# A change to a kernel

A Trainium2 kernel in Tile for eight cores. Each change is traced through the code before it is run; then its result is given, and at the end why.

## The inputs

From the reference program:

~~~python
kernel_name = 'mk_macaron_d1_jaxref_r4_bfeb35'
_drawn_inputs = setup_float32
def setup_float32(seed: int=0):
    np.random.seed(seed)
    _w = jnp.asarray
    def _L0_attn_setup():
        import jax, jax.numpy as jnp
        import numpy as np
        B, S, D = (4, 1024, 256)
        H = 16
        HD = D // H
        def feature_map(x):
            return jnp.exp(-jnp.square(x) * 0.5)
        key = jax.random.key(0)
        ks = jax.random.split(key, 9)
        s = 1.0 / np.sqrt(D)
        return {'x': jax.random.normal(ks[0], (B, S, D), dtype=jnp.float32), 'Wq': jax.random.normal(ks[1], (D, D), dtype=jnp.float32) * s, 'bq': jax.random.normal(ks[2], (D,), dtype=jnp.float32) * s, 'Wk': jax.random.normal(ks[3], (D, D), dtype=jnp.float32) * s, 'bk': jax.random.normal(ks[4], (D,), dtype=jnp.float32) * s, 'Wv': jax.random.normal(ks[5], (D, D), dtype=jnp.float32) * s, 'bv': jax.random.normal(ks[6], (D,), dtype=jnp.float32) * s, 'Wo': jax.random.normal(ks[7], (D, D), dtype=jnp.float32) * s, 'bo': jax.random.normal(ks[8], (D,), dtype=jnp.float32) * s}
    _L0_attn_in = _L0_attn_setup()
    def _L0_ffn_setup():
        import jax, jax.numpy as jnp
        import numpy as np
        CAPACITY_FACTOR = 1.25
        key = jax.random.key(0)
        k1, k2, k3, k4 = jax.random.split(key, 4)
        B, T, D, F, E = (4, 1024, 256, 1024, 8)
        s = 0.02
        return {'x': jax.random.normal(k1, (B, T, D), dtype=jnp.float32), 'wg': jax.random.normal(k2, (D, E), dtype=jnp.float32) * s, 'W1': jax.random.normal(k3, (E, D, F), dtype=jnp.float32) * s, 'b1': jnp.zeros((E, F), dtype=jnp.float32), 'W2': jax.random.normal(k4, (E, F, D), dtype=jnp.float32) * s, 'b2': jnp.zeros((E, D), dtype=jnp.float32)}
    _L0_ffn_in = _L0_ffn_setup()
    _d = {'L0_attn_x': _L0_attn_in['x'], 'L0_attn_Wq': _L0_attn_in['Wq'], 'L0_attn_bq': _L0_attn_in['bq'], 'L0_attn_Wk': _L0_attn_in['Wk'], 'L0_attn_bk': _L0_attn_in['bk'], 'L0_attn_Wv': _L0_attn_in['Wv'], 'L0_attn_bv': _L0_attn_in['bv'], 'L0_attn_Wo': _L0_attn_in['Wo'], 'L0_attn_bo': _L0_attn_in['bo'], 'L0_ffn_wg': _L0_ffn_in['wg'], 'L0_ffn_W1': _L0_ffn_in['W1'], 'L0_ffn_b1': _L0_ffn_in['b1'], 'L0_ffn_W2': _L0_ffn_in['W2'], 'L0_ffn_b2': _L0_ffn_in['b2']}
    _x0 = _d['L0_attn_x']
    _d['L0_attn_x'] = jax.random.normal(jax.random.fold_in(jax.random.key(0), 1), (8, 512, 256), dtype=_x0.dtype)
    del _x0
    return _d
def setup_float32(seed=0):
    import zlib
    import numpy as np
    out = dict(_drawn_inputs(seed))
    spreads = {'L0_ffn_b1': (0.0, 0.8), 'L0_ffn_b2': (0.0, 0.776)}
    factors = {'L0_attn_bq': 5.461,
     'L0_attn_bk': 5.699,
     'L0_attn_bo': 7.665,
     'L0_ffn_wg': 3.876,
     'L0_ffn_W1': 5.173,
     'L0_ffn_W2': 4.786}
    for name, (base, spread) in spreads.items():
        noise = np.random.default_rng([zlib.crc32(name.encode()), seed]).standard_normal(out[name].shape)
        drawn = base * np.exp(spread * noise) if base else spread * noise
        out[name] = jnp.asarray(drawn.astype(out[name].dtype))
    for name, factor in factors.items():
        out[name] = (out[name] * factor).astype(out[name].dtype)
    return out
def setup_inputs():
    return {k: jnp.asarray(v).astype(jnp.bfloat16) for k, v in setup_float32(0).items()}
~~~

## The kernel

This version passes the check below. Parts that the changes do not touch are left out, as marked.

~~~python
from concourse import bass, mybir
from concourse.replica_groups import get_dma_mask_from_physical, logical_to_physical_core_id
from concourse.libnrt import PhysicalAddress
F32 = mybir.dt.float32
BF = mybir.dt.bfloat16
FP = mybir.dt.float16
I32 = mybir.dt.int32
ACT = mybir.ActivationFunctionType
ALU = mybir.AluOpType
AX = mybir.AxisListType
ENG = mybir.EngineType
E, D, F, T, NT, CAP = 8, 256, 1024, 512, 4, 641
W = 512
NB = 3
WF = 160
WG = 256
ORDER = [1, 2, 3, 4, 5, 6, 7, 0]
GROUP = [list(range(8))]
def input_shard_spec():
    return {"L0_attn_x": (("core_a", "core_b", "hbm"), None, None)}
def kernel(tc, ins, outs):
    nc = tc.nc
    x = ins["L0_attn_x"]
    out = outs[0]
    PE, SC, V, G = nc.tensor, nc.scalar, nc.vector, nc.gpsimd
    with (
        tc.sbuf_pool(name="const", bufs=1) as cp,
        tc.sbuf_pool(name="wk", bufs=1) as wk,
        tc.sbuf_pool(name="hp", bufs=2) as hp,
        tc.manual_schedule(engines={ENG.PE, ENG.Activation, ENG.DVE, ENG.Pool}),
    ):
        psum = {}
        def open_psum(name):
            psum["cm"] = tc.psum_pool(name=name, bufs=1)
            psum["pool"] = psum["cm"].__enter__()
        def close_psum():
            psum["cm"].__exit__(None, None, None)
        def bank(shape, dt, name):
            return psum["pool"].tile(shape, dt, name=name, tag="b", bufs=8)
        def bank2(name, tag="b"):
            return psum["pool"].tile([128, W], F32, name=name, tag=tag, bufs=2)
        def bank_pair(name):
            return psum["pool"].tile([128, 2, W], F32, name=name, tag="p", bufs=2)
        def fbank(name):
            return bank([128, W], F32, name)
        open_psum("ps1")
        x_sb = wk.tile([128, NT, D], BF, name="x_sb", tag="x_sb")
        xin = x[0].rearrange("(t p) d -> p t d", p=128)
        nc.sync.dma_start(out=x_sb[:, 0:2, :], in_=xin[:, 0:2, :])
        SC.dma_start(out=x_sb[:, 2:4, :], in_=xin[:, 2:4, :])
        wg_sb = cp.tile([128, 2, E], BF, name="wg_sb")
        SC.dma_start(out=wg_sb[:], in_=ins["L0_ffn_wg"].rearrange("(p k) e -> p k e", k=2))
        rows = cp.tile([128, 128], BF, name="rows")
        V.memset(rows[64:128, :], 0.0)
        rows2 = cp.tile([8, D], BF, name="rows2")
        ones2 = cp.tile([128, D], FP, name="ones2")
        V.memset(ones2[:], 1.0)
        ones = ones2[:, 0:128]
        brow = cp.tile([128, 4, D], BF, name="brow")
        V.memset(brow[:].rearrange("p a b -> p (a b)").bitcast(F32), 0.0)
        w1_sb = [cp.tile([128, 2, F], BF, name=f"w1_{e}") for e in range(E)]
        w2_sb = [cp.tile([128, 8, D], BF, name=f"w2_{e}") for e in range(E)]
        wa = {n: cp.tile([128, 2, D], BF, name="wa_" + n) for n in "qkvo"}
        def load_w1(e):
            src = ins["L0_ffn_W1"][e].rearrange("(p k) f -> p k f", k=2)
            for k in range(2):
                nc.sync.dma_start(out=w1_sb[e][:, k, :], in_=src[:, k, :])
        def load_w2(e):
            src = ins["L0_ffn_W2"][e].rearrange("(f p) d -> p f d", p=128)
            for k in range(2):
                nc.sync.dma_start(out=w2_sb[e][:, 4 * k : 4 * k + 4, :], in_=src[:, 4 * k : 4 * k + 4, :])
        load_w1(ORDER[0])
        for j in range(E):
# ... lines 74 to 86 left out
        cm0 = cp.tile([128, D], BF, name="cm0")
        V.memset(cm0[:], -1.0 / D)
        eps = cp.tile([128, 1], F32, name="eps")
        V.memset(eps[:], 1e-5)
        idf = cp.tile([128, 128], FP, name="idf")
        G.affine_select(out=idf[:], in_=ones, pattern=[[-1, 128]], compare_op=ALU.is_equal,
                        fill=0.0, base=0, channel_multiplier=1)
        desc = cp.tile([128, 1, E], F32, name="desc")
        G.iota(desc[:, 0, :], pattern=[[-1, E]], base=E, channel_multiplier=0, allow_small_or_imprecise_dtypes=True)
        tri = cp.tile([128, 128], FP, name="tri")
        G.affine_select(out=tri[:], in_=ones, pattern=[[1, 128]], compare_op=ALU.is_gt,
                        fill=0.0, base=0, channel_multiplier=-1)
        base_f = cp.tile([128, 1, E], F32, name="base_f")
        G.iota(base_f[:, 0, :], pattern=[[W, E]], base=-2048 - W, channel_multiplier=0, allow_small_or_imprecise_dtypes=True)
        G.memset(base_f[:, 0, 0:1], (E - 1) * W - 2048.0)
        cmat = cp.tile([128, 2, D + 2], BF, name="cmat")
# ... lines 103 to 106 left out
        iota = cp.tile([128, E, W], FP, name="iota")
        G.iota(iota[:, :, 0:WF], pattern=[[W, E], [1, WF]], base=-2048, channel_multiplier=0,
               allow_small_or_imprecise_dtypes=True)
        tri8 = cp.tile([128, 8, 8], F32, name="tri8")
        G.affine_select(out=tri8[:], in_=ones2[:, 0:64].rearrange("p (a b) -> p a b", b=8),
                        pattern=[[1, 8], [-1, 8]], compare_op=ALU.is_gt, fill=0.0, base=0, channel_multiplier=0)
        ysta = wk.tile([128, E, 2, W], BF, name="ysta")
        G.memset(ysta[:].bitcast(F32), 0.0)
        idb = cp.tile([128, 128], BF, name="idb")
        V.tensor_copy(out=idb[:], in_=idf[:])
        yc = wk.tile([128, 2, 2 * W], BF, name="yc")
# ... lines 118 to 121 left out
        def bc(ap, shape):
            return ap.to_broadcast(shape)
        def rsqrt(dst, var, scale):
            SC.activation(out=dst, in_=var, func=ACT.Ln, bias=eps[:], scale=scale)
            SC.activation(out=dst, in_=dst, func=ACT.Exp, scale=-0.5)
        SH = [128, NT, E]
        def keep_warm(n, a):
            for i in range(n):
                PE.matmul(a, lhsT=idf[:], rhs=ones2[:], start=True, stop=True, skip_group_check=True)
        def route(lg, rstd, L):
            R = {}
            mx = wk.tile([128, NT, 1], F32, name=f"mx{L}")
            V.tensor_reduce(out=mx[:, :, 0], in_=lg, axis=AX.X, op=ALU.max)
            eq = wk.tile(SH, F32, name=f"eq{L}")
            V.tensor_tensor(out=eq[:], in0=lg, in1=bc(mx[:], SH), op=ALU.is_ge)
            V.tensor_tensor(out=eq[:], in0=eq[:], in1=bc(desc[:], SH), op=ALU.mult)
            m2 = wk.tile([128, NT, 1], F32, name=f"m2{L}")
            V.tensor_reduce(out=m2[:, :, 0], in_=eq[:], axis=AX.X, op=ALU.max)
            oh = wk.tile(SH, FP, name=f"oh{L}")
            V.tensor_tensor(out=oh[:], in0=bc(desc[:], SH), in1=bc(m2[:], SH), op=ALU.is_equal)
            step = wk.tile(SH, FP, name=f"step{L}")
# ... lines 143 to 150 left out
            if L == 2:
                upto = wk.tile(SH, FP, name="upto")
# ... lines 153 to 162 left out
            if L == 2:
                lc = wk.tile(SH, F32, name=f"lc{L}")
                V.tensor_tensor(out=lc[:], in0=lg, in1=bc(mx[:], SH), op=ALU.subtract)
                V.tensor_tensor(out=lc[:], in0=lc[:], in1=bc(rstd[:].unsqueeze(2), SH), op=ALU.mult)
                cnt = wk.tile([1, E], I32, name=f"cnt{L}")
                V.tensor_scalar(out=cnt[:], in0=pr[0:1, 0, :], scalar1=1.0, scalar2=None, op0=ALU.max)
                ohs = wk.tile(SH, F32, name=f"ohs{L}")
                V.tensor_tensor(out=ohs[:], in0=pr[:, 1 : 1 + NT, :], in1=oh[:], op=ALU.mult)
                xw = wk.tile([1, 1], I32, name=f"xw{L}")
                V.tensor_reduce(out=xw[:], in_=pr[0:1, 0, :], axis=AX.X, op=ALU.max)
                slot = wk.tile([128, NT], F32, name=f"slot{L}")
# ... lines 174 to 176 left out
            obase = wk.tile(SH, F32, name=f"obase{L}")
            V.tensor_tensor(out=obase[:], in0=oh[:], in1=bc(base_f[:], SH), op=ALU.mult)
            ob = wk.tile([128, NT], F32, name=f"ob{L}")
            V.tensor_reduce(out=ob[:], in_=obase[:], axis=AX.X, op=ALU.add)
            lc = wk.tile(SH, F32, name=f"lc{L}")
            V.tensor_tensor(out=lc[:], in0=lg, in1=bc(mx[:], SH), op=ALU.subtract)
            cnt = wk.tile([1, E], I32, name=f"cnt{L}")
            V.tensor_scalar(out=cnt[:], in0=pr[0:1, 0, :], scalar1=1.0, scalar2=None, op0=ALU.max)
            ohs = wk.tile(SH, F32, name=f"ohs{L}")
            V.tensor_tensor(out=ohs[:], in0=pr[:, 1 : 1 + NT, :], in1=oh[:], op=ALU.mult)
            xw = wk.tile([1, 1], I32, name=f"xw{L}")
            V.tensor_reduce(out=xw[:], in_=pr[0:1, 0, :], axis=AX.X, op=ALU.max)
            rk = wk.tile([128, NT], F32, name=f"rk{L}")
            V.tensor_reduce(out=rk[:], in_=ohs[:], axis=AX.X, op=ALU.add)
            slot = wk.tile([128, NT], F32, name=f"slot{L}")
            sti = wk.tile([1, E], I32, name=f"sti{L}")
            ts = wk.tile([128, 2, E], F32, name=f"ts{L}")
# ... lines 194 to 200 left out
        def starts2(R):
            ts = wk.tile([128, 2, E], F32, name="ts2")
            V.tensor_copy(out=ts[:, 0, :], in_=R["pr"][:, 0, :])
            V.tensor_copy(out=ts[:, 1, :], in_=R["pst"][:, 0, :])
            R["ts"] = ts
        def start_regs(R):
            ts = R["ts"]
            sti = wk.tile([1, 2, E], I32, name="sti2")
            V.tensor_copy(out=sti[:, 0, :], in_=ts[0:1, 1, :])
            V.tensor_scalar(out=sti[:, 1, :], in0=ts[0:1, 1, :], scalar1=ts[0:1, 0, E - 1 : E], scalar2=None, op0=ALU.add)
            R["sti"] = sti
        def load_counts(R, eng):
            _, vals = nc.values_load_multi_w_load_instructions(
                R["cnt"][:], engines=[eng], min_val=1, max_val=T,
                skip_runtime_bounds_check_because="a count of 512 one-hot rows, raised to at least 1")
            return vals
        def shapes(R, eng, nm, L):
            vals = load_counts(R, {"pe": ENG.PE, "act": ENG.Activation, "dve": ENG.DVE}[nm])
            for h in range(2):
                g = range(4 * h, 4 * h + 4)
                eng.move_shape([sreg[nm][i] for i in g], [[(1, vals[i])] for i in g])
                if nm == "pe" and L == 2:
                    eng.move_shape([sreg[nm][8 + i] for i in g], [[(0, vals[i])] for i in g])
                if nm == "act":
                    eng.move_shape([sreg[nm][8 + i] for i in g], [[(1, vals[i]), (W, NB)] for i in g])
                    if L == 2:
                        eng.move_shape([sreg[nm][16 + i] for i in g], [[(1, vals[i]), (W, 2)] for i in g])
        def softmax_terms(R, L):
            R["ex"] = wk.tile(SH, F32, name=f"ex{L}")
            SC.activation(out=R["ex"][:], in_=R["lc"][:], func=ACT.Exp)
            SC.preload_act_table(ACT.Gelu)
        def ptiles(L):
            return [(wk.tile([128, 5, W], BF, name=f"Pa{L}_{t}", tag=f"Pa{t}"),
                     wk.tile([128, 3, W], BF, name=f"Pb{L}_{t}", tag=f"Pb{t}")) for t in range(NT)]
        def pslice(P, t, es):
            return P[t][0][:, es, :] if es.stop <= 5 else P[t][1][:, es.start - 5 : es.stop - 5, :]
        def onehot(R, P, scale, es, ts=range(NT), eng=V):
            for t in ts:
                kw = dict(scalar2=scale[:, t : t + 1], op1=ALU.mult) if scale is not None else dict(scalar2=None)
                eng.tensor_scalar(out=pslice(P, t, es)[:, :, 0:WF], in0=iota[:, es, 0:WF],
                                scalar1=R["slot"][:, t : t + 1], op0=ALU.is_equal, **kw)
        def largest(R):
            _, (nmax,) = nc.values_load_multi_w_load_instructions(
                R["xw"][:], engines=[ENG.Pool], min_val=0, max_val=T,
                skip_runtime_bounds_check_because="the largest count of 512 one-hot rows")
            R["nmax"] = nmax
        def onehot_rest(R, P, scale):
            largest(R)
            nmax = R["nmax"]
            for lo, hi in ((WF, WG), (WG, W)):
                with tc.If(nmax > lo):
                    G.iota(iota[:, :, lo:hi], pattern=[[W, E], [1, hi - lo]], base=lo - 2048, channel_multiplier=0,
                           allow_small_or_imprecise_dtypes=True)
                    for t in range(NT):
                        kw = dict(scalar2=scale[:, t : t + 1], op1=ALU.mult) if scale is not None else dict(scalar2=None)
                        for es in (slice(0, 5), slice(5, 8)):
                            G.tensor_scalar(out=pslice(P, t, es)[:, :, lo:hi], in0=iota[:, es, lo:hi],
                                            scalar1=R["slot"][:, t : t + 1], op0=ALU.is_equal, **kw)
        def counts(R, L):
# ... lines 260 to 273 left out
            allc = wk.tile([128, 8, E], F32, name=f"allc{L}")
# ... lines 275 to 280 left out
        def capacity(R, L):
            mc = wk.tile([128, 8, E], F32, name=f"mc{L}")
            G.tensor_tensor(out=mc[:], in0=R["allc"][:], in1=bc(mask8[:], [128, 8, E]), op=ALU.mult)
            for n in (4, 2, 1):
                G.tensor_tensor(out=mc[:, 0:n, :], in0=mc[:, 0:n, :], in1=mc[:, n : 2 * n, :], op=ALU.add)
            if L == 2:
                G.tensor_tensor(out=mc[:, 0:1, :], in0=mc[:, 0:1, :], in1=R["ts"][:, 1:2, :], op=ALU.subtract)
            sc2 = wk.tile(SH, F32, name=f"sc2{L}")
            G.tensor_tensor(out=sc2[:], in0=R["oh"][:], in1=bc(mc[:, 0:1, :], SH), op=ALU.mult)
            for n in (4, 2, 1):
                G.tensor_tensor(out=sc2[:, :, 0:n], in0=sc2[:, :, 0:n], in1=sc2[:, :, n : 2 * n], op=ALU.add)
            gr = wk.tile([128, NT], F32, name=f"gr{L}")
            G.tensor_tensor(out=gr[:], in0=sc2[:, :, 0], in1=R["rk"][:], op=ALU.add)
            G.tensor_scalar(out=gr[:], in0=gr[:], scalar1=float(CAP), scalar2=0.5, op0=ALU.is_lt, op1=ALU.mult)
            cw = wk.tile([128, NT, 1], FP if L == 1 else F32, name=f"cw{L}")
            G.tensor_tensor(out=cw[:, :, 0], in0=R["sm"][:], in1=gr[:], op=ALU.mult)
            R["cw"] = cw
        def softmax_sum(R, L):
            comp = wk.tile([128, NT, 1], FP, name=f"comp{L}")
            if L == 2:
                cs = wk.tile([128, NT], F32, name="cs")
                V.tensor_scalar(out=cs[:], in0=R["slot"][:], scalar1=R["ts"][:, 0, E - 1 : E], scalar2=None, op0=ALU.add)
                wrap = wk.tile([128, NT], F32, name="wrap")
                V.tensor_scalar(out=wrap[:], in0=cs[:], scalar1=float(T), scalar2=-float(T), op0=ALU.is_ge, op1=ALU.mult)
                V.tensor_tensor(out=comp[:, :, 0], in0=cs[:], in1=wrap[:], op=ALU.add)
                R["comp"] = comp
                return
            sc1 = wk.tile(SH, F32, name=f"sc1{L}")
            V.tensor_tensor(out=sc1[:], in0=R["oh"][:], in1=bc(R["ts"][:, 1:2, :], SH), op=ALU.mult)
            cr = wk.tile([128, NT], F32, name=f"cr{L}")
            V.tensor_reduce(out=cr[:], in_=sc1[:], axis=AX.X, op=ALU.add)
            V.tensor_tensor(out=comp[:, :, 0], in0=cr[:], in1=R["rk"][:], op=ALU.add)
            R["comp"] = comp
            softmax_norm(R, L)
        def softmax_norm(R, L):
            sm = wk.tile([128, NT], F32, name=f"sm{L}")
            V.tensor_reduce(out=sm[:], in_=R["ex"][:], axis=AX.X, op=ALU.add)
            V.reciprocal(out=sm[:], in_=sm[:])
            R["sm"] = sm
        def row_of(col, name):
            pc = fbank("p" + name)[:] if name[-1] != "2" else bank2("p" + name)[:]
            for t in range(NT):
                PE.matmul(pc[:, t * 128 : (t + 1) * 128], lhsT=col[:, t, :].to_broadcast([128, 128]), rhs=idf[:],
                          start=True, stop=True, skip_group_check=True)
            r = wk.tile([128, T], FP, name=name, tag=name[:-1])
            SC.copy(out=r[:], in_=pc)
            return r
        def comp_rows(R, L):
            R["cb"] = row_of(R["comp"], f"compb{L}")
            R["PT"] = wk.tile([128, NT, T], FP, name="PT", tag="PT")
        def match(R, eng, cs):
            for c in cs:
                eng.tensor_scalar(out=R["PT"][:, c, :], in0=R["cb"][:], scalar1=pcol[:, c : c + 1], scalar2=None,
                                  op0=ALU.is_equal)
        def cw_rows(R, L):
            R["cwb"] = row_of(R["cw"], f"cwb{L}")
        def weigh(R, cs):
            for c in cs:
                V.tensor_tensor(out=R["PT"][:, c, :], in0=R["PT"][:, c, :], in1=R["cwb"][:], op=ALU.mult)
        def experts(R, P, scale, xl, L, hooks):
            spe, sdv = sreg["pe"], sreg["dve"]
            sac, sac4 = sreg["act"][0:8], sreg["act"][8:16]
            xg, h, psx, psy = {}, {}, {}, {}
            hook = lambda *key: hooks.get(key, lambda: None)()
            def gather_mm(j):
                e = ORDER[j]
                for k in range(2):
                    psx[e, k] = fbank(f"psx{L}_{e}_{k}")
                    for t in range(NT):
                        PE.matmul(psx[e, k][:].shape_from_register(spe[e]), lhsT=xl(t, k),
                                  rhs=pslice(P, t, slice(j, j + 1))[:, 0, :].shape_from_register(spe[e]), start=(t == 0), stop=(t == NT - 1))
            def gather_ev(j):
                e = ORDER[j]
                xg[e] = hp.tile([128, 2, W], BF, name=f"xg{L}_{e}", tag="xg", bufs=3)
                for k in range(2):
                    V.tensor_copy(out=xg[e][:, k, :].shape_from_register(sdv[e]),
                                  in_=psx[e, k][:].shape_from_register(sdv[e]))
            def up(j, pr_):
                e = ORDER[j]
                if e not in h:
                    h[e] = hp.tile([128, 8, W], BF, name=f"h{L}_{e}", tag="h")
                    h[e, 1] = hp.tile([128, NB, W], FP, name=f"hb{L}_{e}", tag="hb")
                for f in (2 * pr_, 2 * pr_ + 1):
                    ps = fbank(f"psh{L}_{e}_{f}")
                    for k in range(2):
                        PE.matmul(ps[:].shape_from_register(spe[e]), lhsT=w1_sb[e][:, k, f * 128 : (f + 1) * 128],
                                  rhs=xg[e][:, k, :].shape_from_register(spe[e]), start=(k == 0), stop=(k == 1))
                    if f < NB:
                        V.tensor_scalar(out=h[e, 1][:, f, :].shape_from_register(sdv[e]),
                                        in0=ps[:].shape_from_register(sdv[e]), scalar1=b1c(e, f), scalar2=None,
                                        op0=ALU.add)
                    else:
                        SC.activation(out=h[e][:, f, :].shape_from_register(sac[e]),
                                      in_=ps[:].shape_from_register(sac[e]), func=ACT.Gelu, bias=b1c(e, f))
            def up_last(j):
                e = ORDER[j]
                SC.activation(out=h[e][:, 0:NB, :].shape_from_register(sac4[e]),
                              in_=h[e, 1][:].shape_from_register(sac4[e]), func=ACT.Gelu)
            def down(j, f):
                e = ORDER[j]
                if f == FO[0]:
                    psy[e] = [fbank(f"psy{L}_{e}_{k}") for k in range(2)]
                for k in range(2):
                    PE.matmul(psy[e][k][:].shape_from_register(spe[e]), lhsT=w2_sb[e][:, f, k::2],
                              rhs=h[e][:, f, :].shape_from_register(spe[e]), start=(f == FO[0]), stop=(f == FO[-1]))
            def down_ev(j):
                e = ORDER[j]
                last = j == E - 1
                for k in range(2):
                    dst = yc[:, k, 0:W] if last else ysta[:, e, k, :]
                    if last and k == 1:
                        SC.activation(out=dst.shape_from_register(sac[e]), in_=psy[e][k][:].shape_from_register(sac[e]),
                                      func=ACT.Identity, bias=b2c(e, k))
                    else:
                        V.tensor_scalar(out=dst.shape_from_register(sdv[e]), in0=psy[e][k][:].shape_from_register(sdv[e]),
                                        scalar1=b2c(e, k), scalar2=None, op0=ALU.add)
                if not last:
                    G.tensor_copy(out=yc[:, :, bass.ds(R["start"][e], WF)], in_=ysta[:, e, :, 0:WF])
                if j == E - 2:
                    with tc.If(R["nmax"] > WF):
                        for u in ORDER[:-1]:
                            G.tensor_copy(out=yc[:, :, bass.ds(R["start"][u], W)], in_=ysta[:, u, :, :])
            FO = [3, 0, 1, 2, 4, 5, 6, 7]
            PO = [0, 2, 1, 3]
# ... lines 405 to 421 left out
            for e in range(E):
                if e + 1 < E:
                    for p in PO:
                        up(e + 1, p)
                    up_last(e + 1)
                if e + 2 == E:
                    SC.preload_act_table_set("natural_log_exp_and_others")
                if 1 < e < E - 1:
                    keep_warm(4, bank([128, D], F32, f"warme{e}")[:])
                for f in FO:
                    down(e, f)
                if e + 3 < E:
# ... lines 434 to 439 left out
        def experts2(R, xl, hooks):
            spe, sdv, sac = sreg["pe"], sreg["dve"], sreg["act"]
            h, psy, pair = {}, {}, {}
            hook = lambda *key: hooks.get(key, lambda: None)()
            P = [wk.tile([128, T], BF, name=f"P2_{t}", tag=f"Pa{t}") for t in range(NT)]
            xg = [wk.tile([128, 2, W], BF, name=f"xg2_{e}", tag=f"Pb{e}") if e < NT else
                  hp.tile([128, 2, W], BF, name=f"xg2_{e}", tag="xg", bufs=3) if e < E - 1 else
                  wk.tile([128, 2, W], BF, name=f"xg2_{e}", tag="x_sb") for e in range(E)]
            def up(e, f):
                if e not in h:
                    h[e] = hp.tile([128, 8, W], BF, name=f"h2_{e}", tag="h")
                    h[e, 1] = hp.tile([128, NB, W], FP, name=f"hb2_{e}", tag="hb")
                if f >= 4:
                    if f % 2 == 0:
                        pair[e] = bank_pair(f"psp2_{e}_{f}")
                    ps = pair[e][:, f % 2, :]
                    PE.matmul(ps.shape_from_register(spe[e]), lhsT=rows[:],
                              rhs=idb[:, 8 * e + f : 8 * e + f + 1].to_broadcast([128, W]).shape_from_register(spe[8 + e]),
                              start=True, stop=False)
                else:
                    ps = bank2(f"psh2_{e}_{f}")[:]
                for k in range(2):
                    PE.matmul(ps.shape_from_register(spe[e]), lhsT=w1_sb[e][:, k, f * 128 : (f + 1) * 128],
                              rhs=xg[e][:, k, :].shape_from_register(spe[e]), start=(k == 0 and f < 4), stop=(k == 1))
                if f >= 4:
                    if f % 2:
                        SC.activation(out=h[e][:, f - 1 : f + 1, :].shape_from_register(sac[16 + e]),
                                      in_=pair[e][:].shape_from_register(sac[16 + e]), func=ACT.Gelu)
                elif f < NB:
                    V.tensor_scalar(out=h[e, 1][:, f, :].shape_from_register(sdv[e]),
                                    in0=ps.shape_from_register(sdv[e]), scalar1=b1c(e, f), scalar2=None, op0=ALU.add)
                else:
                    SC.activation(out=h[e][:, f, :].shape_from_register(sac[e]),
                                  in_=ps.shape_from_register(sac[e]), func=ACT.Gelu, bias=b1c(e, f))
            def up_last(e):
                SC.activation(out=h[e][:, 0:NB, :].shape_from_register(sac[8 + e]),
                              in_=h[e, 1][:].shape_from_register(sac[8 + e]), func=ACT.Gelu)
            def down(e, f):
                if f == FO[0]:
                    psy[e] = [bank2(f"psy2_{e}_{k}", "y" if e < E - 1 else "b") for k in range(2)]
                for k in range(2):
                    PE.matmul(psy[e][k][:].shape_from_register(spe[e]), lhsT=w2_sb[e][:, f, k::2],
                              rhs=h[e][:, f, :].shape_from_register(spe[e]), start=(f == FO[0]), stop=(f == FO[-1]))
            def down_ev(e):
                last = e == E - 1
                for k in range(2):
                    dst = (yc[:, k, 0:W] if last else ysta[:, e, k, :])
                    if last and k == 1:
                        SC.activation(out=dst.shape_from_register(sac[e]), in_=psy[e][k][:].shape_from_register(sac[e]),
                                      func=ACT.Identity, bias=b2c(e, k))
                    else:
                        V.tensor_scalar(out=dst.shape_from_register(sdv[e]),
                                        in0=psy[e][k][:].shape_from_register(sdv[e]), scalar1=b2c(e, k),
                                        scalar2=None, op0=ALU.add)
                if e < E - 2:
                    G.tensor_copy(out=yc[:, :, bass.ds(R["out"][e], WF)], in_=ysta[:, e, :, 0:WF])
                elif e == E - 2:
                    for k in range(2):
                        V.tensor_copy(out=yc[:, k, bass.ds(R["vout"], WF)], in_=ysta[:, e, k, 0:WF])
                    with tc.If(R["vmax"] > WF):
                        V.tensor_copy(out=yc[:, :, bass.ds(R["vout"], W)], in_=ysta[:, e, :, :])
                if e == E - 3:
                    with tc.If(R["nmax"] > WF):
                        for u in range(E - 2):
                            G.tensor_copy(out=yc[:, :, bass.ds(R["out"][u], W)], in_=ysta[:, u, :, :])
            UO = [4, 5, 0, 1, 6, 7, 2, 3]
            FO = [4, 5, 6, 7, 3, 0, 1, 2]
            starts2(R)
            for t in range(NT):
                V.tensor_scalar(out=P[t][:], in0=iota[:, 4, :], scalar1=R["slot"][:, t : t + 1],
# ... lines 510 to 512 left out
            open_psum("ps2")
            psx = [bank2(f"psx{k}", "y") for k in range(2)]
            for t in range(NT):
                for k in range(2):
                    PE.matmul(psx[k][:], lhsT=xl(t, k), rhs=P[t][:], start=(t == 0), stop=(t == NT - 1))
            shapes(R, V, "dve", 2)
            V.tensor_tensor(out=mean2[:], in0=mean2[:], in1=x3c[:, :, D : D + 1], op=ALU.add)
            for t in range(NT):
                uncentre(t)
            V.tensor_copy(out=xg[0][:, 0, :].shape_from_register(sdv[0]), in_=psx[0][:].shape_from_register(sdv[0]))
            SC.activation(out=xg[0][:, 1, :].shape_from_register(sac[0]), in_=psx[1][:].shape_from_register(sac[0]),
                          func=ACT.Identity)
            V.tensor_copy(out=xgc[:, 0, 0:T], in_=psx[0][:])
            SC.copy(out=xgc[:, 1, 0:T], in_=psx[1][:])
            counts(R, 2)
            with tc.If(R["nmax"] > WF):
                for e in range(1, E):
                    G.tensor_copy(out=xg[e][:, :, WF:W], in_=xgc[:, :, bass.ds(R["start"][e] + WF, W - WF)])
            for e in range(1, E):
                G.tensor_copy(out=xg[e][:, :, 0:WF], in_=xgc[:, :, bass.ds(R["start"][e], WF)])
            for f in UO:
                up(0, f)
            up_last(0)
            hook("first")
            for e in range(E):
                ups = [lambda f=f: up(e + 1, f) for f in UO] if e + 1 < E else []
                downs = [lambda f=f: down(e, f) for f in FO]
                order = "uuuuu" + "du" * 3 + "ddddd" if e else "dddd" + "uuuu" + "ud" * 4
                for c in order:
                    if c == "d":
                        downs.pop(0)()
                    elif ups:
                        ups.pop(0)()
                    if len(ups) == 2 and c == "u":
                        hook(e)
                if e + 1 < E:
                    up_last(e + 1)
                if e > 2:
                    keep_warm(1 if e < E - 1 else 3, bank2(f"warme2{e}")[:, 0:D])
                down_ev(e)
        pidv = nc.partition_id([ENG.SP, ENG.Activation])
        xT = wk.tile([128, 2, T], BF, name="xT")
        pst = [bank([128, T], BF, f"pst{k}") for k in range(2)]
        for k in range(2):
            for t in range(NT):
                PE.transpose(out=pst[k][:, t * 128 : (t + 1) * 128], in_=x_sb[:, t, k::2], identity=idb[:])
        st1 = wk.tile([128, NT, 6], F32, name="st1")
        mv1 = wk.tile([128, NT, 2], F32, name="mv1")
        for t in range(2):
            V.bn_stats(out=st1[:, t, :], in_=x_sb[:, t, :])
        V.tensor_copy(out=xT[:, 0, :], in_=pst[0][:])
        SC.copy(out=xT[:, 1, :], in_=pst[1][:])
        psl = bank([128, 2 * NT, E], F32, "psl1")
        for k in range(2):
            PE.matmul(psl[:, NT, :], lhsT=ones, rhs=wg_sb[:, k, :], start=(k == 0), stop=(k == 1),
                      skip_group_check=True)
        for k2 in range(2):
            for k in range(2):
                PE.matmul(psl[:, NT + 1 + k2, :], lhsT=cmat[:, k, k2:D:2], rhs=wg_sb[:, k, :], start=(k == 0),
                          stop=(k == 1), skip_group_check=True)
        for t in range(NT):
            for k in range(2):
                PE.matmul(psl[:, t, :], lhsT=xT[:, k, t * 128 : (t + 1) * 128], rhs=wg_sb[:, k, :],
                          start=(k == 0), stop=(k == 1), skip_group_check=True)
        for t in range(2, NT):
            V.bn_stats(out=st1[:, t, :], in_=x_sb[:, t, :])
        for t in range(NT):
            V.bn_aggr(out=mv1[:, t, :], in_=st1[:, t, :])
        wgs = cp.tile([128, 1, E], F32, name="wgs")
        V.tensor_copy(out=wgs[:, 0, :], in_=psl[:, NT, :])
        lg1 = wk.tile(SH, F32, name="lg1")
        V.tensor_tensor(out=lg1[:], in0=bc(mv1[:, :, 0:1], SH), in1=bc(wgs[:], SH), op=ALU.mult)
        V.tensor_tensor(out=lg1[:], in0=psl[:, 0:NT, :], in1=lg1[:], op=ALU.subtract)
        wgc = cp.tile([128, 2, E], FP, name="wgc")
        rstd1 = wk.tile([128, NT], F32, name="rstd1")
        rsqrt(rstd1[:], mv1[:, :, 1], 1.0)
        nb1 = wk.tile([128, NT], F32, name="nb1")
        V.scalar_tensor_tensor(out=nb1[:], in0=mv1[:, :, 0], scalar=-1.0, in1=rstd1[:], op0=ALU.mult, op1=ALU.mult)
        xn1 = wk.tile([128, NT, D], FP, name="xn1", tag="xn")
# ... lines 592 to 599 left out
        cols = cp.tile([128, 80], F32, name="cols")
        def bias_cols():
            psb = bank([128, 80], BF, "psb")
            PE.transpose(out=psb[:, 0:64], in_=rows[0:64, :], identity=idb[0:64, 0:64])
            for k in range(2):
                PE.transpose(out=psb[:, 64 + 8 * k : 72 + 8 * k], in_=rows2[:, k::2], identity=idb[0:8, 0:8])
            V.tensor_copy(out=cols[:], in_=psb[:])
        b1c = lambda e, f: cols[:, 8 * e + f : 8 * e + f + 1]
        b2c = lambda e, k: cols[:, 64 + 8 * k + e : 65 + 8 * k + e]
        onehot_rest(R1, P1, None)
        mask8 = cp.tile([128, 8, 1], F32, name="mask8")
        G.tensor_copy(out=mask8[:], in_=tri8[:, bass.ds(pid, 1), :].rearrange("p a b -> p b a"))
        pcol = cp.tile([128, NT], F32, name="pcol")
# ... lines 613 to 616 left out
        xgc = wk.tile([128, 2, 2 * W], BF, name="xgc")
        G.memset(xgc[:].bitcast(F32), 0.0)
        bd1 = cp.tile([128, 8, 16], FP, name="bd1")
        bdo = cp.tile([128, 8, 16], FP, name="bdo")
        G.affine_select(out=bd1[:], in_=ones.rearrange("p (a b) -> p a b", b=16), pattern=[[-16, 8], [0, 16]],
                        compare_op=ALU.is_ge, fill=0.0, base=0, channel_multiplier=1)
        G.affine_select(out=bdo[:], in_=bd1[:], pattern=[[16, 8], [0, 16]],
                        compare_op=ALU.is_ge, fill=0.0, base=15, channel_multiplier=-1)
        HT = T // 2
# ... lines 626 to 628 left out
        def a_bias(i, js):
            for j in js:
                pq[i, j] = bank([128, 2, HT], F32, f"pqkv{j}{i}")
                for m in range(2):
                    PE.matmul(pq[i, j][:, m, :], lhsT=brow[:, j, m * 128 : (m + 1) * 128], rhs=ones2[:],
                              start=(m == 0), stop=False, skip_group_check=True)
        def residual1():
            for i in range(2):
                a = bank([128, 2, HT], F32, f"accc{i}")
                for k2 in range(2):
                    for k in range(2):
                        PE.matmul(a[:, k2, :], lhsT=cmat[:, k, k2:D:2], rhs=xT[:, k, hs[i]],
                                  start=(k == 0 and k2 == 0), stop=False, skip_group_check=True)
                accc.append(a)
# ... lines 643 to 650 left out
        ysc = wk.tile([128, NT, D + 2], BF, name="ysc", tag="ysc")
# ... lines 652 to 658 left out
        sq = [hp.tile([128, 2, HT], BF, name=f"sqx{i}", tag="sq") for i in range(2)]
        lnv = [hp.tile([128, HT], F32, name=f"lnv{i}", tag="lnv", bufs=1) for i in range(2)]
        rb = [hp.tile([128, 1, HT], FP, name=f"rb{i}", tag="rb") for i in range(2)]
        c2 = [hp.tile([128, 2, HT], BF, name=f"c2{i}", tag="sq2") for i in range(2)]
        xn2 = [hp.tile([128, 2, HT], FP, name=f"xn2{i}", tag="xn2") for i in range(2)]
        s4 = [hp.tile([128, 4, HT], FP, name=f"s4{i}", tag="s4") for i in range(2)]
        vb = [hp.tile([128, 2, HT], BF, name=f"vb{i}", tag="vb") for i in range(2)]
        eqk = {}
        qv = [hp.tile([128, 2, HT], BF, name=f"qv{i}", tag="qv") for i in range(2)]
        x3b = wk.tile([128, 2, T], BF, name="x3b")
        def a_accc(i, ks=(0, 1)):
            for k in ks:
                for c in range(NT):
                    PE.matmul(accc[i][:, k, :], lhsT=ysc[:, c, k:D:2], rhs=R1["PT"][:, c, hs[i]], start=False,
                              stop=(c == NT - 1), skip_group_check=True)
        def a_sq(i):
            SC.activation(out=sq[i][:], in_=accc[i][:], func=ACT.Square)
            V.tensor_copy(out=c2[i][:], in_=accc[i][:])
        def a_var(i):
            pvar[i] = bank([128, HT], F32, f"pvar{i}")
            for k in range(2):
                PE.matmul(pvar[i][:], lhsT=ones, rhs=sq[i][:, k, :], start=(k == 0), stop=(k == 1),
                          skip_group_check=True)
        def a_norm(i):
            SC.activation(out=lnv[i][:], in_=pvar[i][:], func=ACT.Ln, bias=eps[:], scale=1.0 / D)
            SC.activation(out=rb[i][:, 0, :], in_=lnv[i][:], func=ACT.Exp, scale=-0.5)
            V.tensor_tensor(out=xn2[i][:], in0=c2[i][:], in1=bc(rb[i][:], [128, 2, HT]), op=ALU.mult)
        def a_proj(i, j):
            for k in range(2):
                for m in range(2):
                    PE.matmul(pq[i, j][:, m, :], lhsT=wa["qkv"[j]][:, k, m * 128 : (m + 1) * 128],
                              rhs=xn2[i][:, k, :], start=False, stop=(k == 1), skip_group_check=True)
            if j < 2:
                SC.activation(out=s4[i][:, 2 * j : 2 * j + 2, :], in_=pq[i, j][:], func=ACT.Square)
        def a_v(i):
            (V.tensor_copy if i == 0 else SC.copy)(out=vb[i][:], in_=pq[i, 2][:])
        def a_add(i):
            V.tensor_tensor(out=s4[i][:, 0:2, :], in0=s4[i][:, 0:2, :], in1=s4[i][:, 2:4, :], op=ALU.add)
        def a_exp(i):
            eqk[i] = hp.tile([128, 2, HT], FP, name=f"eqk{i}", tag="sq2")
            SC.activation(out=eqk[i][:], in_=s4[i][:, 0:2, :], func=ACT.Exp, scale=-0.5)
        def a_co(i):
            pco[i] = bank([128, 2, HT], F32, f"pco{i}")
            for m in range(2):
                PE.matmul(pco[i][:, m, :], lhsT=bdo[:].rearrange("p a b -> p (a b)"), rhs=eqk[i][:, m, :],
                          start=True, stop=True, skip_group_check=True)
            for m in range(2):
                V.tensor_tensor(out=qv[i][:, m, :], in0=pco[i][:, m, :], in1=vb[i][:, m, :], op=ALU.mult)
        def a_bo(i):
            for k in range(2):
                PE.matmul(accc[i][:, k, :], lhsT=brow[:, 3, k::2], rhs=ones2[:], start=False, stop=False,
                          skip_group_check=True)
        def a_wo(i):
            for m in range(2):
                for k in range(2):
                    PE.matmul(accc[i][:, k, :], lhsT=wa["o"][:, m, k::2], rhs=qv[i][:, m, :], start=False,
                              stop=(m == 1), skip_group_check=True)
            SC.copy(out=x3b[:, :, hs[i]], in_=accc[i][:])
        psl2 = {}
        pcs = {}
        ssq = wk.tile([128, NT], F32, name="ssq")
        def ln3(i):
            if i == 0:
                psl2[0] = bank([128, NT, E], F32, "psl2")
            for t in (2 * i, 2 * i + 1):
                for k in range(2):
                    PE.matmul(psl2[0][:, t, :], lhsT=x3b[:, k, t * 128 : (t + 1) * 128], rhs=wgc[:, k, :],
                              start=(k == 0), stop=(k == 1), skip_group_check=True)
            for t in (2 * i, 2 * i + 1):
                pcs[t] = bank([128, D + 2], F32, f"pcs{t}")
                for k in range(2):
                    PE.matmul(pcs[t][:], lhsT=x3b[:, k, t * 128 : (t + 1) * 128], rhs=cmat[:, k, :],
                              start=(k == 0), stop=(k == 1), skip_group_check=True)
        def ln3_sq(i):
            if i == 0:
                psl2["junk"] = hp.tile([128, NT, D], BF, name="junk", tag="s4")
            junk = psl2["junk"]
            for t in (2 * i, 2 * i + 1):
                SC.activation(out=junk[:, t, :], in_=pcs[t][:, 0:D], func=ACT.Square, accum_out=ssq[:, t : t + 1])
        def ln3_ev(i):
            for t in (2 * i, 2 * i + 1):
                SC.copy(out=x3c[:, t, :], in_=pcs[t][:])
# ... lines 741 to 769 left out
        for t in range(NT):
            for c in range(NT):
                PE.matmul(pmean[:, t : t + 1], lhsT=R1["PT"][:, c, t * 128 : (t + 1) * 128], rhs=ysc[:, c, D : D + 1],
                          start=(c == 0), stop=(c == NT - 1), skip_group_check=True)
        mean2 = wk.tile([128, NT, 1], F32, name="mean2")
        V.tensor_tensor(out=mean2[:, :, 0], in0=pmean[:], in1=mv1[:, :, 0], op=ALU.add)
        a_wo(0)
        a_wo(1)
        ln3(0)
        ln3_sq(0)
        x3c = wk.tile([128, NT, D + 2], BF, name="x3c")
        ln3(1)
        rstd3 = wk.tile([128, NT], F32, name="rstd3")
        ln3_sq(1)
        rsqrt(rstd3[:], ssq[:], 1.0 / D)
        R2 = route(psl2[0][:], rstd3, 2)
        ln3_ev(0)
        ln3_ev(1)
        softmax_terms(R2, 2)
        largest(R2)
        keep_warm(8, bank([128, D], F32, "warm3")[:])
        shapes(R2, PE, "pe", 2)
        shapes(R2, SC, "act", 2)
        x3m = wk.tile([128, NT, D], FP, name="x3m", tag="xn")
        def uncentre(t):
            V.tensor_scalar(out=x3m[:, t, :], in0=x3c[:, t, 0:D], scalar1=mean2[:, t, :], scalar2=None, op0=ALU.add)
        experts2(R2, lambda t, k: x3c[:, t, k:D:2],
                 {("first",): lambda: (softmax_sum(R2, 2), softmax_norm(R2, 2)),
                  (0,): lambda: capacity(R2, 2), (1,): lambda: comp_rows(R2, 2),
                  (2,): lambda: match(R2, G, [0]), (3,): lambda: match(R2, G, [1]),
                  (4,): lambda: match(R2, G, [2]), (5,): lambda: match(R2, G, [3])})
        ys = wk.tile([128, NT, D], BF, name="ys", tag="ysc")
        for c in range(NT):
            pt = (bank_pair(f"pt{c}")[:, 0, :] if c < 2 else bank2(f"pt{c}")[:]).bitcast(BF)[:, 0:D].rearrange("p (k a) -> p k a", k=2)
            for k in range(2):
                PE.transpose(out=pt[:, k, :], in_=yc[:, k, c * 128 : (c + 1) * 128], identity=idb[:])
            eng = V.tensor_copy if c % 2 == 0 else SC.copy
            eng(out=ys[:, c, :].rearrange("p (a k) -> p k a", k=2), in_=pt)
        fin = [wk.tile([128, D], BF, name=f"fin{t}") for t in range(NT)]
        every = [wk.tile([128, E, D], BF, name=f"every{t}", tag=f"Pa{t}") for t in range(NT)]
        po = [bank_pair(f"po{t}")[:, 0, 0:D] for t in range(2)] + [bank2(f"po{t}", "y")[:, 0:D] for t in range(2, 4)]
        keep_warm(1, po[3])
        for t in range(NT):
            for c in range(NT):
                PE.matmul(po[t], lhsT=R2["PT"][:, c, t * 128 : (t + 1) * 128], rhs=ys[:, c, :], start=(c == 0),
                          stop=(c == NT - 1), skip_group_check=True)
            V.scalar_tensor_tensor(out=fin[t][:], in0=po[t], scalar=R2["cw"][:, t, :], in1=x3m[:, t, :],
                                   op0=ALU.mult, op1=ALU.add)
        close_psum()
        with tc.collective(replica_groups=GROUP, shared_outs=[v[:, :, 0:D] for v in every], sems=NT) as cc:
            for arm in tc.SwitchCoreId([ENG.Pool], n=128):
                r = arm.logical % 8
                first = arm.logical - r
                phys = [logical_to_physical_core_id(first + i, arm.node_id_4) for i in range(8)]
                dst = PhysicalAddress.from_phys(phys[0])
                masks = [get_dma_mask_from_physical(p, phys[0]) for p in phys]
                for t in range(NT if r else 0):
                    cc.remote_dma(every[t][:, r, 0:D], fin[t][:], remote_sem=cc.sems[t], pid=dst.pnc,
                                  routing_id=dst.rid, dma_engine_mask=masks[r])
                if r == 0:
                    cc.wait_entry_barrier(synchronizes=[v[:, :, 0:D] for v in every])
# ... lines 831 to 839 left out
~~~

## The check

Each version is built for the chip and then run in the instruction-level simulator with its race detector on. The run must end, and the outputs must be finite and agree with the reference within bounds. A version can fail by a data race, a semaphore race, a deadlock, NaN or inf, wrong values, a read of memory that it has not written, or a refusal by the build. The simulator fills memory that was never written with NaN and refuses most reads of bytes that still belong to an earlier tile. Tile gives a tile its slot at its first write; tiles of one tag take their slots in the order in which the code first writes them, while other ready work may be reordered; a deadlock over slots is found when the kernel is built.

## Change 1, to the kernel above

~~~diff
--- before.py
+++ after.py
@@ -37,10 +37,10 @@
             psum["cm"].__exit__(None, None, None)
         def bank(shape, dt, name):
             return psum["pool"].tile(shape, dt, name=name, tag="b", bufs=8)
-        def bank2(name, tag="b"):
+        def bank2(name, tag="y"):
             return psum["pool"].tile([128, W], F32, name=name, tag=tag, bufs=2)
         def bank_pair(name):
-            return psum["pool"].tile([128, 2, W], F32, name=name, tag="p", bufs=2)
+            return psum["pool"].tile([128, 2, W], F32, name=name, tag="p", bufs=3)
         def fbank(name):
             return bank([128, W], F32, name)
         open_psum("ps1")
@@ -318,7 +318,7 @@
             V.reciprocal(out=sm[:], in_=sm[:])
             R["sm"] = sm
         def row_of(col, name):
-            pc = fbank("p" + name)[:] if name[-1] != "2" else bank2("p" + name)[:]
+            pc = fbank("p" + name)[:] if name[-1] != "2" else bank_pair("p" + name)[:, 0, :]
             for t in range(NT):
                 PE.matmul(pc[:, t * 128 : (t + 1) * 128], lhsT=col[:, t, :].to_broadcast([128, 128]), rhs=idf[:],
                           start=True, stop=True, skip_group_check=True)
@@ -448,48 +448,35 @@
             def up(e, f):
                 if e not in h:
                     h[e] = hp.tile([128, 8, W], BF, name=f"h2_{e}", tag="h")
-                    h[e, 1] = hp.tile([128, NB, W], FP, name=f"hb2_{e}", tag="hb")
-                if f >= 4:
-                    if f % 2 == 0:
-                        pair[e] = bank_pair(f"psp2_{e}_{f}")
-                    ps = pair[e][:, f % 2, :]
-                    PE.matmul(ps.shape_from_register(spe[e]), lhsT=rows[:],
-                              rhs=idb[:, 8 * e + f : 8 * e + f + 1].to_broadcast([128, W]).shape_from_register(spe[8 + e]),
-                              start=True, stop=False)
-                else:
-                    ps = bank2(f"psh2_{e}_{f}")[:]
+                if f % 2 == 0:
+                    pair[e] = bank_pair(f"psh2_{e}_{f}")
+                ps = pair[e][:, f % 2, :]
+                PE.matmul(ps.shape_from_register(spe[e]), lhsT=rows[:],
+                          rhs=idb[:, 8 * e + f : 8 * e + f + 1].to_broadcast([128, W]).shape_from_register(spe[8 + e]),
+                          start=True, stop=False)
                 for k in range(2):
                     PE.matmul(ps.shape_from_register(spe[e]), lhsT=w1_sb[e][:, k, f * 128 : (f + 1) * 128],
-                              rhs=xg[e][:, k, :].shape_from_register(spe[e]), start=(k == 0 and f < 4), stop=(k == 1))
-                if f >= 4:
-                    if f % 2:
-                        SC.activation(out=h[e][:, f - 1 : f + 1, :].shape_from_register(sac[16 + e]),
-                                      in_=pair[e][:].shape_from_register(sac[16 + e]), func=ACT.Gelu)
-                elif f < NB:
-                    V.tensor_scalar(out=h[e, 1][:, f, :].shape_from_register(sdv[e]),
-                                    in0=ps.shape_from_register(sdv[e]), scalar1=b1c(e, f), scalar2=None, op0=ALU.add)
-                else:
-                    SC.activation(out=h[e][:, f, :].shape_from_register(sac[e]),
-                                  in_=ps.shape_from_register(sac[e]), func=ACT.Gelu, bias=b1c(e, f))
-            def up_last(e):
-                SC.activation(out=h[e][:, 0:NB, :].shape_from_register(sac[8 + e]),
-                              in_=h[e, 1][:].shape_from_register(sac[8 + e]), func=ACT.Gelu)
+                              rhs=xg[e][:, k, :].shape_from_register(spe[e]), start=False, stop=(k == 1))
+                if f % 2:
+                    SC.activation(out=h[e][:, f - 1 : f + 1, :].shape_from_register(sac[16 + e]),
+                                  in_=pair[e][:].shape_from_register(sac[16 + e]), func=ACT.Gelu)
             def down(e, f):
                 if f == FO[0]:
-                    psy[e] = [bank2(f"psy2_{e}_{k}", "y" if e < E - 1 else "b") for k in range(2)]
-                for k in range(2):
-                    PE.matmul(psy[e][k][:].shape_from_register(spe[e]), lhsT=w2_sb[e][:, f, k::2],
+                    py = bank_pair(f"psy2_{e}") if e == E - 1 else None
+                    psy[e] = [bank2(f"psy2_{e}_{k}", "y")[:] if py is None else py[:, k, :] for k in range(2)]
+                for k in range(2):
+                    PE.matmul(psy[e][k].shape_from_register(spe[e]), lhsT=w2_sb[e][:, f, k::2],
                               rhs=h[e][:, f, :].shape_from_register(spe[e]), start=(f == FO[0]), stop=(f == FO[-1]))
             def down_ev(e):
                 last = e == E - 1
                 for k in range(2):
                     dst = (yc[:, k, 0:W] if last else ysta[:, e, k, :])
                     if last and k == 1:
-                        SC.activation(out=dst.shape_from_register(sac[e]), in_=psy[e][k][:].shape_from_register(sac[e]),
+                        SC.activation(out=dst.shape_from_register(sac[e]), in_=psy[e][k].shape_from_register(sac[e]),
                                       func=ACT.Identity, bias=b2c(e, k))
                     else:
                         V.tensor_scalar(out=dst.shape_from_register(sdv[e]),
-                                        in0=psy[e][k][:].shape_from_register(sdv[e]), scalar1=b2c(e, k),
+                                        in0=psy[e][k].shape_from_register(sdv[e]), scalar1=b2c(e, k),
                                         scalar2=None, op0=ALU.add)
                 if e < E - 2:
                     G.tensor_copy(out=yc[:, :, bass.ds(R["out"][e], WF)], in_=ysta[:, e, :, 0:WF])
@@ -502,8 +489,7 @@
                     with tc.If(R["nmax"] > WF):
                         for u in range(E - 2):
                             G.tensor_copy(out=yc[:, :, bass.ds(R["out"][u], W)], in_=ysta[:, u, :, :])
-            UO = [4, 5, 0, 1, 6, 7, 2, 3]
-            FO = [4, 5, 6, 7, 3, 0, 1, 2]
+            UO = FO = list(range(8))
             starts2(R)
             for t in range(NT):
                 V.tensor_scalar(out=P[t][:], in0=iota[:, 4, :], scalar1=R["slot"][:, t : t + 1],
@@ -532,7 +518,6 @@
                 G.tensor_copy(out=xg[e][:, :, 0:WF], in_=xgc[:, :, bass.ds(R["start"][e], WF)])
             for f in UO:
                 up(0, f)
-            up_last(0)
             hook("first")
             for e in range(E):
                 ups = [lambda f=f: up(e + 1, f) for f in UO] if e + 1 < E else []
@@ -545,10 +530,8 @@
                         ups.pop(0)()
                     if len(ups) == 2 and c == "u":
                         hook(e)
-                if e + 1 < E:
-                    up_last(e + 1)
-                if e > 2:
-                    keep_warm(1 if e < E - 1 else 3, bank2(f"warme2{e}")[:, 0:D])
+                if e == E - 1:
+                    keep_warm(3, bank_pair("warme2")[:, 0, 0:D])
                 down_ev(e)
         pidv = nc.partition_id([ENG.SP, ENG.Activation])
         xT = wk.tile([128, 2, T], BF, name="xT")
@@ -796,8 +779,8 @@
         experts2(R2, lambda t, k: x3c[:, t, k:D:2],
                  {("first",): lambda: (softmax_sum(R2, 2), softmax_norm(R2, 2)),
                   (0,): lambda: capacity(R2, 2), (1,): lambda: comp_rows(R2, 2),
-                  (2,): lambda: match(R2, G, [0]), (3,): lambda: match(R2, G, [1]),
-                  (4,): lambda: match(R2, G, [2]), (5,): lambda: match(R2, G, [3])})
+                  (2,): lambda: match(R2, V, [0]), (3,): lambda: match(R2, V, [1]),
+                  (4,): lambda: match(R2, V, [2]), (5,): lambda: match(R2, V, [3])})
         ys = wk.tile([128, NT, D], BF, name="ys", tag="ysc")
         for c in range(NT):
             pt = (bank_pair(f"pt{c}")[:, 0, :] if c < 2 else bank2(f"pt{c}")[:]).bitcast(BF)[:, 0:D].rearrange("p (k a) -> p k a", k=2)
~~~

### Trace

1. Hunks, in order.
 - `bank2` default tag goes from "b" to "y" (2 bufs, one bank each); `bank_pair` "p" goes from 2 to 3 bufs (two banks each).
 - `row_of` for names ending in "2" takes half of a `bank_pair`.
 - `up` in `experts2`: every f uses a pair, a bias matmul and one two-bank Gelu. `hb2_*` and `up_last` go. `down` puts the last expert's `psy` in a pair, and `psy[e][k]` becomes an access pattern. `down_ev` drops `[:]`.
 - `UO = FO = list(range(8))`.
 - The `up_last(0)` call goes.
 - `up_last(e + 1)` goes; `keep_warm` remains only for e = 7, in a pair.
 - `match` for layer 2 moves from G to V.

2. PSUM space in "ps2". Tags: "y" 2 × 1 bank = 2, "p" 3 × 2 banks = 6; total 8 of 8 banks. Before: "b" 2 + "p" 4 + "y" 2 = 8. Does any printed "ps2" tile still use "b"? `psx` passes "y"; `psy` passes "y"; `pt2`, `pt3` take the default, now "y"; `po` uses "p" and "y"; warm tiles use "p". `warm3` uses `bank` but comes before `experts2`, in "ps1". `counts(R, 2)` is partly left out; the printed lines show no "b" tile there. The sum fits exactly.

3. Bias by matmul for f < 4. Is `rows` valid there? `lhsT=rows[:]` with `rhs=idb[:, 8*e+f]` broadcast gives out[m, n] = rows[8e+f, m]. The row layout follows from `bias_cols`, which transposes `rows[0:64]` into `cols`, and `b1c` reads column 8e+f. So f = 0 of e = 0 uses row 0, f = 3 of e = 7 uses row 59, f = 7 of e = 7 row 63. Rows 64 to 127 are zeroed by `V.memset(rows[64:128, :], 0.0)`, so the 128-deep contraction meets no NaN. The values are the same biases that the removed `b1c` paths added.

4. Accumulation flags. Per f: bias matmul `start=True, stop=False`, then k = 0 and k = 1 with `start=False`. Halves f%2 = 0 and 1 are separate banks (512 fp32 = 2 KiB each), so a start in one does not clear the other's bits; the Trainium skill's PSUM page gives the bank as the zero region. All three matmuls of a group cover the same count v: `spe[e]` is (1, v), `spe[8+e]` is (0, v), prepared for all eight experts when L == 2 by `shapes(R2, PE, "pe", 2)`.

5. The Gelu read. `sac[16+e]` is [(1, v), (W, 2)], applied to both `h[e][:, f-1:f+1, :]` and `pair[e][:]`, each with an inner dimension of W. It reads v columns in each half, exactly those written. Order `UO`: f = 0 allocates, f = 1 evacuates; 2/3, 4/5, 6/7 likewise, so `pair[e]` is never replaced half-filled. All eight h columns get written: (0,1), (2,3), (4,5), (6,7). `hb2` and registers `sac[8+e]` merely lose their layer-2 use.

6. Interleaving. e = 0: "dddd" + "uuuu" + "ud"*4 has 8 u and 8 d. e ≥ 1: 5 + 3 u and 3 + 5 d, again 8 and 8. `down(e, 0)` starts the group and `down(e, 7)` stops it, matching `FO[0]` and `FO[-1]`. A down at f needs h[e] from Gelus issued in the previous trip. For h, with 2 bufs, h[e+1] takes the slot of h[e-1], whose last down is already earlier on PE. No cycle.

7. "p" slots: can PE wait on something behind itself? First tiles: psh2_0_0, _2, _4 take three slots; psh2_0_6 waits for the Gelu of f = 1, which needs only earlier PE work and xg[0]. Trip e = 1: six ups of expert 2 finish, `len(ups) == 2` fires hook(1) once, after f = 5. The sequence is psh2_2_4, pcompb2, psh2_2_6. The hook falls between complete pairs. pcompb2 needs the slot of psh2_2_0, released by its Gelu; its own reader is `SC.copy`, issued ahead of the Gelu of f = 7. `row_of` writes 4 × 128 = 512 columns of half 0 and the copy reads those 512; half 1 is neither written nor read.

8. The last trip. "p" order: psh2_7_2, _4, _6, psy2_7, warme2, pt0, pt1, po0, po1. With three slots: psy2_7 follows psh2_7_2, warme2 follows _4, pt0 follows _6; pt1, po0 and po1 each take a slot that has come free. pt1's transposes read `yc`, so they wait for `down_ev(7)`, whose V read of half 0 and SC read of half 1 come from completed groups and lie in different banks. Those engines wait on nothing later on PE. warme2 has only PE writers, so nothing reads it.

9. "y" order: psx0, psx1, psy2_0 pair, up to psy2_6, then pt2, pt3, then po. psy2_0 waits for the xg[0] and xgc copies of psx on V and SC, issued before. psy2_1 waits for `down_ev(0)`. Is V held by something later? V's queue includes `match` in trips 2 to 5, handled next. For po, tiles are made in order 2, 3 but `keep_warm(1, po[3])` writes po3 first; slots go at first write, so po3 gets pt2's slot after V's copy for c = 2, and po2 gets pt3's after SC's copy. Both copies precede on their queues and depend only on transposes already issued. po3's later `start=True` overwrites the warm data.

10. `match` on V. Operands: out PT fp16 in SBUF, in0 `cb` fp16 in SBUF, scalar1 `pcol` fp32 [128,1]; one tensor input, legal on VectorE. `cb` is written by `SC.copy` in hook(1), before hook(2) uses it; `comp` is produced on V in hook "first". All four c values 0..3 are covered by hooks 2 to 5, all of which fire. Slot "PT": layer 1's last readers are PE matmuls before `experts2`. V waits for SC, which waits for PE's pcompb2, which waits for earlier Gelus: no V work of trip 2 lies on that chain. G loses four ops that nothing else in the printed lines used for ordering.

11. Access-pattern form. `bank2(...)[:]` and `py[:, k, :]` are both [128, W], and all users dropped their `[:]`. The `shape_from_register` counts for psy are one-dimensional on PE, V and SC. `py` is assigned before the comprehension. The pt slices of `bank_pair` and `bank2` keep their bitcast form. Names psh2_e_f, pcompb2 and psy2_7 do not collide.

12. Removed waits. `up_last` ordered Gelu of 0:NB behind V's hb writes; now each Gelu waits for its own matmuls through the pair tile, and down through h. The removed `keep_warm` calls produced unread data only.

13. Weighing. The riskiest new access is the reuse of the two "y" slots across psx, psy, pt and po, with po3 written before po2; it closes on slots being given at first write and on the ys copies preceding `keep_warm(1, po[3])`. The exact 8-bank fit rests on no unprinted "b" tile in "ps2". No fault appears in the printed lines; the version is expected to pass.

Verdict before the run: it passes the check (chance of passing: 88 in 100).

### Result

The version passed the check.

## Why change 1 passed

A near version deadlocked:

~~~text
concourse.bass_interp.DeadlockException: Deadlock detected!
Tile pcompb2_1759 (needed by I-1760, InstMatmult from kernel.py::323) is waiting for a slot of tag 'y' of pool 'ps2' (bufs=2); all of that tag's slots are held by psy2_1_0_1751, psy2_1_1_1752.
If the tiles on a line above must be live at the same time, raise bufs= for their tag or give some of them another tag.
Core 0, ins I-1761, InstMatmult from kernel.py::323 deadlocked waiting for instruction I-1760, InstMatmult from kernel.py::323 to start in instruction I-1761
Core 0, ins I-1762, InstMatmult from kernel.py::323 deadlocked waiting for instruction I-1760, InstMatmult from kernel.py::323 to start in instruction I-1762
[cut]
~~~

From that version to this one:

~~~diff
--- before.py
+++ after.py
@@ -319,5 +319,5 @@
             R["sm"] = sm
         def row_of(col, name):
-            pc = fbank("p" + name)[:] if name[-1] != "2" else bank2("p" + name)[:]
+            pc = fbank("p" + name)[:] if name[-1] != "2" else bank_pair("p" + name)[:, 0, :]
             for t in range(NT):
                 PE.matmul(pc[:, t * 128 : (t + 1) * 128], lhsT=col[:, t, :].to_broadcast([128, 128]), rhs=idf[:],
~~~

The place most likely to break is `pcompb2`, made by hook(1) in trip e = 1. That trip runs `"uuuuu" + "du" * 3 + "ddddd"`. Its first "d" makes the `psy2_1_0` and `psy2_1_1` tiles. The next "u" is the sixth, leaving `len(ups) == 2`, so the hook fires after one of eight downs. The two `psy2_1` tiles are freed only by `down_ev(1)`, after seven more downs.

In the near version `row_of` called `bank2`, whose default tag is now "y" with `bufs=2`. Its message matches: `pcompb2` waits for tag 'y', "held by psy2_1_0_1751, psy2_1_1_1752". The remaining downs stand behind the `pcompb2` matmuls in PE's written order, so the slots never come free.

Here `row_of` uses `bank_pair("p" + name)[:, 0, :]`. Before it, "p" holds `psh2_2_0`, `psh2_2_2` and `psh2_2_4`, each completed by its odd f and read by a Gelu already issued. The first Gelu frees a slot without later PE work. The kernel before the change was safe because `bank2` defaulted to "b", apart from `psy2_1` in "y".

The deciding rule, that a tile waits until its tag has a free slot, comes from the message. A deadlock found while building gives no program, so nothing would reach a chip.

The trace in hindsight. Step 7 decided it: `pcompb2` falls between complete pairs and needs only the slot of `psh2_2_0`, freed by a Gelu already issued. The recounts hold: 2 + 6 = 8 banks, 8 u and 8 d per trip, rows up to 59 and 63. Step 13 ranks the "y" reuse across psx, psy, pt and po as riskiest; the near run points instead to the tag of `pcompb2`, whose failure under "y" the trace never spelled out. Step 2 rested on left-out lines of `counts` for no unprinted "b" tile. Step 3 relied on unprinted loads of `rows`; the passed run settles both for the simulator.

To carry over. When a PSUM helper's default tag changes, list each caller and check what holds that tag's slots where the caller runs; a tile first written inside an open accumulation whose tiles fill the tag deadlocks if their release needs later work on the same engine and `manual_schedule` keeps that engine in written order.
